# A change to a kernel

A Trainium2 kernel in raw Bass. Each change is traced through the code before it is run; then its result is given, and at the end why.

## The inputs

The reference program's inputs, by name, type and shape:

~~~text
x: float32 [8, 256, 128]
ctx_1024: float32 [8, 64, 128]
mask_BxSxS2_bk0: bool [8, 256, 64]
L0_xattn_ln1_g: float32 [128]
L0_xattn_ln1_b: float32 [128]
L0_xattn_ln2_g: float32 [128]
L0_xattn_ln2_b: float32 [128]
L0_xattn_ln3_g: float32 [128]
L0_xattn_ln3_b: float32 [128]
L0_xattn_a1_wq: float32 [128, 128]
L0_xattn_a1_wk: float32 [128, 128]
L0_xattn_a1_wv: float32 [128, 128]
L0_xattn_a1_wo: float32 [128, 128]
L0_xattn_a1_bo: float32 [128]
L0_xattn_a2_wq: float32 [128, 128]
L0_xattn_a2_wk: float32 [128, 128]
L0_xattn_a2_wv: float32 [128, 128]
L0_xattn_a2_wo: float32 [128, 128]
L0_xattn_a2_bo: float32 [128]
L0_xattn_ff_w1: float32 [128, 1024]
L0_xattn_ff_b1: float32 [1024]
L0_xattn_ff_w2: float32 [512, 128]
L0_xattn_ff_b2: float32 [128]
L0_xattn_d_q1: float32 [1]
L0_xattn_d_k1: float32 [1]
L0_xattn_d_v1: float32 [1]
L0_xattn_d_w1: float32 [1]
L0_xattn_d_q2: float32 [1]
L0_xattn_d_k2: float32 [1]
L0_xattn_d_v2: float32 [1]
L0_xattn_d_w2: float32 [1]
L1_xattn_qn_w: float32 [128]
L1_xattn_qn_b: float32 [128]
L1_xattn_cn_w: float32 [128]
L1_xattn_cn_b: float32 [128]
L1_xattn_n2_w: float32 [128]
L1_xattn_n2_b: float32 [128]
L1_xattn_q_w: float32 [128, 128]
L1_xattn_kv_w: float32 [128, 256]
L1_xattn_proj_w: float32 [128, 128]
L1_xattn_proj_b: float32 [128]
L1_xattn_fc1_w: float32 [128, 512]
L1_xattn_fc1_b: float32 [512]
L1_xattn_fc2_w: float32 [512, 128]
L1_xattn_fc2_b: float32 [128]
L2_xattn_W_qkv: float32 [384, 128]
L2_xattn_b_qkv: float32 [384]
L2_xattn_W_o: float32 [128, 128]
L2_xattn_b_o: float32 [128]
L2_xattn_ln_gamma: float32 [128]
L2_xattn_ln_beta: float32 [128]
L3_xattn_sa_wq: float32 [128, 128]
L3_xattn_sa_bq: float32 [128]
L3_xattn_sa_wk: float32 [128, 128]
L3_xattn_sa_bk: float32 [128]
L3_xattn_sa_wv: float32 [128, 128]
L3_xattn_sa_bv: float32 [128]
L3_xattn_sa_wo: float32 [128, 128]
L3_xattn_sa_bo: float32 [128]
L3_xattn_ca_wq: float32 [128, 128]
L3_xattn_ca_bq: float32 [128]
L3_xattn_ca_wk: float32 [128, 128]
L3_xattn_ca_bk: float32 [128]
L3_xattn_ca_wv: float32 [128, 128]
L3_xattn_ca_bv: float32 [128]
L3_xattn_ca_wo: float32 [128, 128]
L3_xattn_ca_bo: float32 [128]
L3_xattn_ln1_g: float32 [128]
L3_xattn_ln1_b: float32 [128]
L3_xattn_ln2_g: float32 [128]
L3_xattn_ln2_b: float32 [128]
L3_xattn_ln3_g: float32 [128]
L3_xattn_ln3_b: float32 [128]
L3_xattn_router_w: float32 [128, 8]
L3_xattn_router_b: float32 [8]
L3_xattn_e_w1: float32 [8, 128, 512]
L3_xattn_e_b1: float32 [8, 512]
L3_xattn_e_w2: float32 [8, 512, 128]
L3_xattn_e_b2: float32 [8, 128]
~~~

## The kernel

This version passes the check below. Parts that the changes do not touch are left out, as marked.

~~~python
from collections import Counter
from contextlib import ExitStack
import numpy as np
import concourse.bass as bass
from concourse import mybir
F32 = mybir.dt.float32
BF16 = mybir.dt.bfloat16
F16 = mybir.dt.float16
U8 = mybir.dt.uint8
I8 = mybir.dt.int8
ALU = mybir.AluOpType
ACT = mybir.ActivationFunctionType
AX = mybir.AxisListType
P = 128
NBATCH = 8
SEQ = 256
CTX = 64
D = 128
H = 16
# ... lines 20 to 29 left out
WEIGHT_SCALE = 64.0
# ... lines 31 to 33 left out
class Attention:
    def __init__(self, name, over_self, norm="pre", bias=True):
        self.name, self.over_self = name, over_self
# ... lines 37 to 41 left out
        self.units = NBATCH * self.per_batch
        self.steps = 2 * self.per_batch
        self.table, n, m, s = {}, 0, 0, 0
        for p in range(self.first, self.last + 1):
            for t in range(self.steps):
                for j, items in enumerate(self.rounds[t % self.per_batch]):
# ... lines 48 to 57 left out
    def batch(self, p, t, kind):
        return 2 * p + (t - self.delay.get(kind, 0)) // self.per_batch + self.ahead[kind]
# ... lines 60 to 64 left out
    def round(self, p, t, j):
        if t < 0:
            p, t = p - 1, t + self.steps
        if j >= len(self.rounds[t % self.per_batch]):
# ... lines 69 to 74 left out
    def rounds_before(self, p, t):
        if t < 0:
            p, t = p - 1, t + self.steps
        if isinstance(p, int):
            return 1 + self.ordinal(max((at[0] for key, at in self.table.items() if key < (p, t, 0)), default=-1))
        t = next(x for x in range(t, self.steps) if self.rounds[x % self.per_batch])
        return self.round(p, t, 0)[0]
# ... lines 82 to 109 left out
class QuantAttention(Attention):
# ... lines 111 to 114 left out
    def shape(self):
        self.heads = UNIT // self.keys
        self.per_batch = 2 * H // self.heads
# ... lines 118 to 156 left out
LAYERS = [
# ... lines 158 to 179 left out
BIASED = 8
HI_BY_VECTOR = 1
STEPS = ["q1", "k1", "v1", "w1", "q2", "k2", "v2", "w2"]
def counts(layer):
# ... lines 184 to 186 left out
                 chunk_turned=NCHUNK, chunk_hT=NCHUNK, up=n, act=n, down=n if layer.experts > 1 else NCHUNK,
                 taken=NCHUNK * layer.experts)
        if layer.norm == "post":
            c["x_scaled"] = NBATCH
        if layer.gated:
            c["gated"] = n
        if layer.experts > 1:
            c.update(hT_part=2 * NCHUNK, u_hi=n // 4, split=n, chain=NCHUNK * layer.chain, routed=NCHUNK * 3, route_exp=NCHUNK * 2, logits=NCHUNK * 3)
        return c
    if isinstance(layer, CrossAttention):
        c = dict(t_done=NBATCH, q_done=NBATCH, g_done=NBATCH, hT_made=NBATCH, q_hi=NBATCH, q_lo=NBATCH, x_added=NBATCH,
                 x_based=NBATCH, scored=2 * layer.HALVES, scored_t=2 * layer.HALVES, context_out=NBATCH,
                 valued=2 * NBATCH, den_ready=NBATCH, context_ready=NBATCH, ctx_done=3, ctx_hi=1, ctx_lo=1,
                 ctx_keyed=1, ctx_keyed_v=1, ctx_valued=2)
        for name in ("maxed", "max_hi", "max_split", "max_turned", "max_landed", "exped"):
            c[name] = layer.HALVES
        if layer.norm != "none":
            for name in ("bn", "stats", "eps_added", "rstd", "z"):
                c[name] = NBATCH
        if layer.norm == "post":
            c["x_scaled"] = NBATCH
        c["shifted"] = NBATCH if layer.norm != "none" else 2
        return c
    if isinstance(layer, SelfAttention):
        n, banks = layer.UNITS, layer.UNITS * layer.banks
        c = dict(scored=banks, maxed=banks, scored_t=banks, exped=banks, max_scaled=n, max_hi=n, max_split=n,
                 max_turned=n, max_landed=n, valued=n, keyed=n, keyed_v=n)
        for name in ("t_done", "qk_done", "v_done", "g_done", "hT_made", "qk_hi", "qk_lo", "v_made", "x_added", "x_based",
                     "bn", "stats", "eps_added", "rstd", "shifted", "z", "x_scaled", "context_out", "den_ready",
                     "context_ready"):
            c[name] = NBATCH
        return c
    n = layer.units
# ... lines 220 to 226 stand in the diff
TOTAL, BASE = Counter(), []
for _layer in LAYERS:
    BASE.append(Counter(TOTAL))
    for _name, _count in counts(_layer).items():
        TOTAL[_name] += _count
SEMAPHORES = list(TOTAL)
def following(index):
    return (LAYERS[index + 1], BASE[index + 1]) if index + 1 < len(LAYERS) else None
A1, A2 = LAYERS[0], LAYERS[1]
JOINED = [(A1, A1.last, 0), (A2, -1, 1), (A1, A1.last, 1), (A2, -1, 2), (A1, A1.last, 2), (A2, -1, 3)]
JOINED += [x for t in range(4) for x in ((A1, A1.last, 3 + t), (A2, 0, t))]
LAST_ROUND = (A1.last, 6)
F0 = LAYERS[2]
TAIL = [(A2, 4, 0), (A2, 4, 1), (F0, 0, None), (A2, 4, 2), (F0, 0, 0), (A2, 4, 3), (F0, 0, 1), (A2, 5, 0), (F0, 0, 2),
        (A2, 5, 1), (F0, 0, 3)]
TURN_BEFORE = (4, 3)
A2.early = sum(key[:2] < (0, 3) for key in A2.table)
A1.late = (A1.table[(*LAST_ROUND, 0)][0], A2.early)
assert A1.late[0] == A1.total[0] - 1
F0, X1, F1, X2, SA, CA, MOE = LAYERS[2:]
def run_of(layer, first, last):
    return [(layer, n) for n in range(first, last + 1)]
def chunk_of(layer, c, *others):
    plan = []
    for k in range(layer.tiles):
        plan += [(layer, (c, k))] + [x for at, x in others if at == k]
    return plan + [(layer, (c, "end"))] + [x for at, x in others if at == "end"]
def context_of(layer):
    return [(layer, (name,)) for name in ("keys", "values0", "values1", "last")]
PLAN = [(F0, (0, "end"))] + chunk_of(F0, 1)
PLAN += chunk_of(F0, 2, *zip((0, 1, 2, 3), [(X1, ("norm",)), (X1, ("normed",))] + context_of(X1)[:2]))
PLAN += chunk_of(F0, 3, *zip((0, 1, 2, 2, 3, 3), context_of(X1)[2:] + run_of(X1, -4, -1)))
PLAN += run_of(X1, 0, 17) + [(F1, (0, "turn"))]
# ... lines 260 to 276 left out
LAST_ON_SECOND = _last[1][0]
# ... lines 278 to 281 left out
def live(index, count=NBATCH):
    return not isinstance(index, int) or 0 <= index < count
def wait(eng, sem, value):
    if not isinstance(value, int) or value > 0:
        eng.wait_ge(sem, value)
# ... lines 287 to 293 left out
    after = following(LAYERS.index(L))
# ... lines 295 to 297 left out
def build(nc, ins, out):
    with ExitStack() as ctx:
# ... lines 300 to 303 left out
        X = sb("X", [P, NBATCH, 2, D])
# ... lines 305 to 312 left out
        score_scale = sb("score_scale", [P, 2])
        neg_scale = sb("neg_scale", [P, 2])
        out_scale = sb("out_scale", [P, 2])
        ident = sb("ident", [P, P])
        ident16 = sb("ident16", [P, P], F16)
# ... lines 318 to 369 left out
        neg_raw = sb("neg_raw", [P, 4, H])
        neg_max = sb("neg_max", [P, 4, H])
# ... lines 372 to 405 left out
        TP = [bank("turned0"), bank("turned1")]
        CO = bank("context")
        RD = bank("rounds")
        S = {n: ctx.enter_context(nc.semaphore("s_" + n)) for n in SEMAPHORES}
# ... lines 410 to 433 left out
        RDS = [RD, TP[1]]
# ... lines 435 to 438 left out
        def wait_for_bank(eng, L, kind, x):
            before = ROUND[L.name, kind, x][1]
            if before:
                name, count = evicted(before)
                eng.wait_ge(S[name], count)
# ... lines 444 to 453 left out
        LOADS = {
            "x": [(X[:, 0:2, :, :], x_in[:, 0:2])],
# ... lines 456 to 459 left out
            "x_rest": [(X[:, 2:NBATCH, :, :], x_in[:, 2:NBATCH])],
# ... lines 461 to 479 left out
        def _(sp):
            for name in LOAD_ORDER:
                for dst, src in LOADS[name]:
                    sp.dma_start(dst, src).then_inc(loaded[name], 16)
            index = [L.name for L in LAYERS].index("sa")
            L, B = LAYERS[index], BASE[index]
            for n in range(L.UNITS):
                b, u = n // QUADS, n % QUADS
                src = slice(32 * u, 32 * u + 32)
                if u == 0:
                    sp.wait_ge(S["qk_lo"], B["qk_lo"] + b + 1)
                if n in (0, QUADS):
                    sp.wait_ge(S["scored_t"], B["scored_t"] - (8 if n == 0 else 0))
                if n >= QUADS:
                    sp.wait_ge(S["keyed"], B["keyed"] + n - QUADS + 1)
                    sp.wait_ge(S["keyed_v"], B["keyed_v"] + n - QUADS + 1)
                    sp.wait_ge(stacked[u], STACK * b)
                if n >= 2 * QUADS:
                    sp.wait_ge(S["scored_t"], B["scored_t"] + L.banks * (n - 2 * QUADS + 1))
                for x, part in enumerate((0, 1, 0)):
                    sp.dma_start(KS[32 * x:32 * x + 32, u, :], qk_parts[src, b % 2, 1, part, :]).then_inc(stacked[u], 16)
                for x, part in enumerate((0, 0, 1)):
                    sp.dma_start(QS[32 * x:32 * x + 32, b % 2, u, :], qk_parts[src, b % 2, 0, part, :])\
                      .then_inc(stacked[u], 16)
            out_v = out.rearrange("b (t p) d -> p b t d", p=P)
            with sp.Fori(0, NBATCH // 2) as i:
                for u in range(2):
                    b = 2 * i + u
                    sp.wait_ge(fin["done"], b + 1)
                    sp.dma_start(out_v[:, b, :, :], final[:, u, :, :]).then_inc(fin["stored"], 16)
            sp.wait_ge(fin["stored"], 16 * NBATCH)
        @block.tensor
        def _(pe):
            def quant_scores(L, B, p, t):
                n, u, b = L.steps * p + t, t % L.per_batch, t // L.per_batch % 2
                if not live(n, L.units):
# ... lines 516 to 522 stand in the diff
                tile = P * (u // 4 if L.over_self else u)
                dst = SC[t % 2]
                if L.over_self:
                    group = slice(32 * (u % 4), 32 * (u % 4) + 32)
                    for h in (0, 512):
                        if h:
                            wait(pe, S["exped"], B["exped"] + n - 1)
                        last = pe.matmul(dst[:, h:h + 512], QS[group, b, 0, tile:tile + P], KBD[group, b, h:h + 512],
                                         start=True, stop=True)
                else:
                    for g in range(2):
                        group = slice(64 * g, 64 * g + 64)
                        if g:
                            wait(pe, S["subbed"], B["subbed"] + n - 1)
                        last = pe.matmul(dst[:, 512 * g:512 * g + 512], QS[group, b, 0, tile:tile + P],
                                         KBD[group, b, 0:8 * CTX], start=True, stop=True)
                last.then_inc(S["scored"], 1)
            def quant_turn(L, B, p, t):
                t -= L.lag
                n, ring = L.steps * p + t, t % 4
                if not live(n, L.units):
                    return
                made = "normed" if L.over_self else "rounded"
                wait(pe, S[made], B[made] + n + 1)
                wait(pe, S["landed"], B["landed"] + n - 1)
                dst = TP[t % 2][:, :].bitcast(F16)
# ... lines 549 to 554 stand in the diff
                if not live(n, L.units):
                    return
                wait(pe, S["landed"], B["landed"] + n + 1)
                if u == 0:
                    wait(pe, S["context_out"], B["context_out"] + L.batch(p, t, "M"))
                    if not L.over_self:
                        wait(pe, S["v_cast"], B["v_cast"] + L.batch(p, t, "M") + 1)
                src, at = PT16[:, t % 2, :], P * (u // 4 if L.over_self else u)
                for j in range(2):
                    for g in range(4):
                        c = 256 * g + P * j
                        value = V16[:, b, j, 4 * g + u % 4, :] if L.over_self else VC16[:, b, 2 * g + j, :]
                        last = pe.matmul(CO[32 * g:32 * g + 32, at:at + P], value, src[:, c:c + P],
                                         start=(j == 0 and (u % 4 == 0 or not L.over_self)),
                                         stop=(j == 1 and (u % 4 == 3 or not L.over_self)), skip_group_check=True)
                last.then_inc(S["valued"], 1)
            def query_scores(L, B, n, k):
                if not live(n, L.UNITS):
                    return
                u, b = n % QUADS, n // QUADS
                if k == 0:
                    pe.wait_ge(stacked[u], STACK * (b + 1))
                    pe.wait_ge(S["keyed"], B["keyed"] + n + 1)
                    pe.wait_ge(S["keyed_v"], B["keyed_v"] + n + 1)
                m = L.banks * n + k
                dst = SQ[m % 2]
                wait(pe, S["maxed"], B["maxed"] + max(m - 1, 0))
                keys = KBD[0:96, b % 2, UNIT * u:UNIT * u + UNIT].rearrange("p (g k) -> p g k", g=4)
                i, heads, kn = (0, slice(0, 4), P) if k == 0 else (1, slice(2 * k - 2, 2 * k), SEQ)
                view = dst.rearrange("p (g k) -> p g k", k=kn)
                pe.matmul(view, QS[0:96, b % 2, u, P * i:P * i + P], keys[:, heads, 0:kn], start=True, stop=False,
                          skip_group_check=True)
                pe.matmul(view[:, :, kn - P:kn], ident_b[:, :], causal_b[:, 0, None, :].to_broadcast([P, 512 // kn, P]),
                          start=False, stop=True, skip_group_check=True).then_inc(S["scored"], 1)
            def turn_halves(L, B, n):
# ... lines 590 to 593 left out
                for i in range(2):
                    last = pe.transpose(TP[0][:, :].bitcast(F16)[:, P * i:P * i + P], max_halves[:, n % 2, i, :],
                                        ident16[:, :])
                last.then_inc(S["max_turned"], 1)
            def turn_parts(L, B, n, ring):
# ... lines 599 to 602 left out
                for i in range(2):
                    last = pe.transpose(TP[0][:, :].bitcast(BF16)[:, P * i:P * i + P], max_parts[:, ring, i, :],
                                        ident_b[:, :])
                last.then_inc(S["max_turned"], 1)
            def key_scores(L, B, n, k):
# ... lines 608 to 614 left out
                kt, heads, qn = (0, range(2 * k, 2 * k + 2), SEQ) if k < 2 else (1, range(4), P)
                view = SK[m % 2].rearrange("p (g q) -> p g q", q=qn)
                for i, g in enumerate(heads):
# ... lines 618 to 620 left out
                pe.matmul(view[:, :, 0:P], ident_b[:, :], causal_b[:, 1, None, :].to_broadcast([P, 512 // qn, P]),
# ... lines 622 to 670 left out
            def half_scores(L, B, n):
                if not live(n, L.HALVES):
                    return
                b, a, ring = n // 2, n % 2, n // 2 % 4
# ... lines 675 to 684 left out
                wait(pe, S["maxed"], B["maxed"] + n)
                if L.masked:
                    for x in range(2):
                        pe.matmul(SQ[x].rearrange("p (i g k) -> p i g k", i=2, g=QUADS), ident_b[:, :],
                                  mask_b[:, b, :, None, :].to_broadcast([P, 2, QUADS, CTX]), start=True, stop=False,
                                  skip_group_check=True)
                for i in range(2):
                    for part, (q, k) in enumerate(((0, 0), (0, 1), (1, 0))):
                        for x in range(2):
                            group = slice(32 * (2 * a + x), 32 * (2 * a + x) + 32)
                            last = pe.matmul(SQ[x][:, 256 * i:256 * i + 256], q_parts[group, ring, q, P * i:P * i + P],
# ... lines 696 to 700 left out
            def half_keys(L, B, n):
                if not live(n, L.HALVES):
                    return
                b, a, ring = n // 2, n % 2, n // 2 % 4
# ... lines 705 to 707 left out
                if L.masked:
                    for x in range(2):
                        pe.matmul(SK[x].rearrange("p (j q) -> p j q", j=2), ident_b[:, :],
                                  maskT_b[:, b, None, :].to_broadcast([P, 2, SEQ]), start=True, stop=False,
                                  skip_group_check=True)
                for j in range(2):
                    for part, (q, k) in enumerate(((0, 0), (0, 1), (1, 0))):
                        for x in range(2):
                            group = slice(32 * (2 * a + x), 32 * (2 * a + x) + 32)
                            pe.matmul(SK[x][:, 256 * j:256 * j + 256],
                                      KCTX[group, b, k, 2 * j:2 * j + 2, :].rearrange("p g k -> p (g k)"),
                                      q_parts[group, ring, q, :], start=(not L.masked and j == 0 and part == 0),
# ... lines 720 to 741 left out
            def cross_round(L, B, kind, x):
# ... lines 743 to 746 left out
                if kind == "T":
# ... lines 748 to 751 left out
                    for i in range(2):
                        src = X[:, x, i, :] if L.norm == "none" else z[:, x % 2, i, :]
# ... lines 754 to 807 left out
            def round_of(L, B, p, t, j):
# ... lines 809 to 811 left out
                wait(pe, S["round_free"], B["round_free"] + at[0])
                bank = RD
                items = [x for x in L.rounds[t % L.per_batch][j] if live(L.batch(p, t, x[0][0]))]
# ... lines 815 to 822 left out
                        wait(pe, S["context_out"], B["context_out"] + batch + 1)
                        for i in range(2):
                            last = pe.matmul(dst[:, P * i:P * i + P], context[:, b, P * i:P * i + P], w(L.name + "_o"),
                                             start=True, stop=True)
                    elif kind == "V" and L.over_self:
                        for i in range(2):
                            last = pe.matmul(dst[:, P * i:P * i + P], hT[:, b, P * i:P * i + P], w(L.name + "_v"),
                                             start=True, stop=True)
                    elif kind == "V":
                        last = pe.matmul(dst[:, 0:P], ctxT[:, batch, :, :].rearrange("p a k -> p (a k)"),
                                         w(L.name + "_v"), start=True, stop=True)
                    elif kind[0] == "Q" or L.over_self:
                        weight = by_unit[:, "QK".index(kind[0]), :] if L.name == "a1" else w(f"{L.name}_{kind[0].lower()}")
                        last = pe.matmul(dst, weight, hT[:, b, :], start=True, stop=True)
                    else:
                        last = pe.matmul(dst[:, 0:CTX], w(L.name + "_k"), ctxT[:, batch, 0, :], start=True, stop=True)
                last.then_inc(S["round_done"], 1)
            BANK_READERS = ("exped", "maxed", "subbed", "landed", "max_landed", "context_out", "round_free", "act",
                            "hT_made", "q_lo", "qk_lo", "v_made", "x_added", "ctx_lo", "ctx_valued", "gated", "taken", "chunk_hT", "routed")
            def early_chunk(L, c, k):
                B = BASE[LAYERS.index(L)]
                if k is None:
                    pe.wait_ge(S["round_free"], B["round_free"] - 2)
                    chunk_turn(L, B, c)
                    return
                up(L, B, c, k)
                if k > 0:
                    down(L, B, c, k - 1)
            def quant_step(L, p, t):
                if L is F0:
                    early_chunk(L, p, t)
                    return
                if L is A2 and isinstance(p, int) and (p, t) == TURN_BEFORE:
# ... lines 856 to 861 stand in the diff
                quant_values(L, B, p, t)
                if n_rounds > 1:
                    round_of(L, B, p, t, 1)
            def attention(L, B):
                L.run_quant(pe, quant_step)
            def chunk_turn(L, B, c):
                wait(pe, S["z"], B["z"] + 2 * c + 2)
                if isinstance(c, int) and (L.name, "C", c) in ROUND:
                    wait_for_bank(pe, L, "C", c)
                else:
                    wait(pe, S["chunk_hT"], B["chunk_hT"] + c)
                dst = bank_of(L, "C", c)
                for i in range(4):
                    last = pe.transpose(dst[:, P * i:P * i + P], z[:, i // 2, i % 2, :], ident[:, :])
                last.then_inc(S["chunk_turned"], 1)
            def up(L, B, c, k):
                n = L.tiles * c + k
                dst, h = SC[k % 2], hT[:, :, :].rearrange("p a k -> p (a k)")
                if k == 0:
                    wait(pe, S["chunk_hT"], B["chunk_hT"] + c + 1)
                wait(pe, S["act"], B["act"] + n - 1)
                if L is F1 and c == 0 and k < 2:
                    pe.wait_ge(S["exped" if k else "maxed"], B["exped" if k else "maxed"])
                if L.gated:
                    wait(pe, S["gated"], B["gated"] + n - 1)
                    if isinstance(c, int) and (c, k) in ((0, 0), (0, 1)):
                        pe.wait_ge(S["exped"], B["exped"] + k - 1)
                    pe.matmul(dst[:, 512:1024], ff0_up[:, FF + P * k:FF + P * k + P], h, start=True, stop=True)
                    last = pe.matmul(dst[:, 0:512], ff0_up[:, P * k:P * k + P], h, start=True, stop=True)
                else:
                    last = pe.matmul(dst[:, 0:512], ff1_up[:, P * k:P * k + P], h, start=True, stop=True)
                last.then_inc(S["up"], 1)
            def down(L, B, c, k):
# ... lines 895 to 902 left out
                for i in range(4):
                    last = pe.matmul(TP[0][:, P * i:P * i + P], U[:, k % 2, P * i:P * i + P], weight[:, k, :],
# ... lines 905 to 928 left out
            def experts(L, B):
# ... lines 930 to 940 left out
                def down(c, k):
# ... lines 942 to 945 left out
                    if isinstance(c, int) and (c, k) == (0, 4):
                        name, count = evicted(LAST_ON_SECOND)
                        pe.wait_ge(S[name], count)
# ... lines 949 to 952 left out
                    for i in range(4):
                        dst = TP[e % 2][:, P * i:P * i + P]
# ... lines 955 to 994 left out
                def head(c, k):
# ... lines 996 to 1001 left out
                    if k == "first":
                        pe.wait_ge(weights_split, 6 * EXPERTS)
                        pe.wait_ge(S["maxed"], B["maxed"])
                        pe.wait_ge(S["exped"], B["exped"])
                        up(c, 0)
                        up(c, 1)
                for layer, step in HEAD:
                    if layer is L:
                        head(*step)
                    else:
                        plan_step(layer, step)
                chunk(0, True)
                with pe.Fori(1, NCHUNK - 1) as c:
                    chunk(c, True)
                chunk(NCHUNK - 1, False)
            pe.wait_ge(loaded["a"], N_LOADS["a"])
            pe.wait_ge(setup_v, V_SETUP)
            pe.wait_ge(regrouped, 1)
            for i, L in enumerate((A1, A2)):
                if L is A2:
                    pe.wait_ge(loaded["b"], N_LOADS["b"])
                    pe.wait_ge(loaded["ff"], N_LOADS["ff"])
                attention(L, BASE[i])
            for s in BANK_READERS:
                if s != "chunk_hT":
                    wait(pe, S[s], BASE[2][s])
            for L, step in PLAN:
                plan_step(L, step)
            experts(MOE, BASE[-1])
        @block.scalar
        def _(act):
            def quant_exps(L, B, p, t):
                n, ring = L.steps * p + t, t % 4
                if not live(n, L.units):
# ... lines 1036 to 1043 stand in the diff
                                          bias=neg_max[:, ring, h:h + 1], scale=scale,
                                          accum_out=row_sum[:, ring, h:h + 1])
                    if h == (1 if L.over_self else BIASED - 1):
                        last.then_inc(S["exped_half"], 1)
                if not L.over_self:
                    act.wait_ge(S["subbed"], B["subbed"] + n + 1)
                    rest = E[:, ring, CTX * BIASED:]
                    last = act.activation(rest, rest, ACT.Exp, scale=scale)
                last.then_inc(S["exped"], 1)
            def land_halves(L, B, n):
                if not live(n, L.UNITS):
                    return
                act.wait_ge(S["max_turned"], B["max_turned"] + n + 1)
                wait(act, S["scored_t"], B["scored_t"] + L.banks * (n - 2 * QUADS + 1))
                act.activation(QS[96:P, n // QUADS % 2, n % QUADS, :], TP[0][96:P, :].bitcast(F16)[:, 0:SEQ], ACT.Copy)\
                   .then_inc(S["max_landed"], 1)
            def exps(L, B, n, k):
                if not live(n, L.UNITS):
                    return
                m = L.banks * n + k
                act.wait_ge(S["scored_t"], B["scored_t"] + m + 1)
                if k == 0:
                    wait(act, S["valued"], B["valued"] + n - 1)
                act.activation(PT[:, n % 2, 512 * k:512 * k + 512], SK[m % 2], ACT.Exp).then_inc(S["exped"], 1)
            def parts_hi(L, B, x):
                if not live(x):
                    return
                src = bank_of(L, "QK", x)
                act.wait_ge(S["qk_done"], B["qk_done"] + x + 1)
                if x >= 2:
                    for u in range(QUADS):
                        act.wait_ge(stacked[u], STACK * (x - 1))
                for i in range(2):
                    last = act.activation(qk_parts[:, x % 2, i, 0, :], src[:, SEQ * i:SEQ * i + SEQ], ACT.Identity,
# ... lines 1078 to 1093 left out
            def context_hi(L, B):
# ... lines 1095 to 1103 left out
                else:
                    ins_ = act.activation(dst, src, ACT.Copy)
                ins_.then_inc(S["ctx_hi"], 1)
            def make_masks():
                act.wait_ge(loaded["b"], N_LOADS["b"])
                act.activation(maskT_b[:, :, :].rearrange("p b q -> p (b q)"), maskT_u8.rearrange("p b q -> p (b q)"),
                               ACT.Copy, scale=MASKED)
                act.activation(mask_b[:, :, :, :].rearrange("p b t k -> p (b t k)"),
                               mask_u8.rearrange("p b t k -> p (b t k)"), ACT.Copy, scale=MASKED).then_inc(masks_made, 1)
            def queries_hi(L, B, x):
# ... lines 1114 to 1121 left out
                else:
                    ins_ = act.activation(dst, src, ACT.Copy)
                ins_.then_inc(S["q_hi"], 1)
            def take_turned(L, B, x):
# ... lines 1126 to 1129 left out
                if L.norm == "none":
                    ins_ = act.activation(dst, src, ACT.Copy)
                else:
                    ins_ = act.activation(dst, src, ACT.Identity, bias=col(L.name + "_b"), scale=col(L.name + "_g"))
                ins_.then_inc(S["hT_made"], 1)
            def half_land(L, B, n):
# ... lines 1136 to 1139 left out
                act.activation(max_in[:, n % 2, :], TP[0][:, :].bitcast(BF16)[:, 0:SEQ], ACT.Copy)\
# ... lines 1141 to 1149 left out
            def cross_take_context(L, B, x):
# ... lines 1151 to 1154 left out
                act.activation(raw_context[:, x % 2, :], CO[:, :], ACT.Copy).then_inc(S["context_out"], 1)
            def cross_normed(L, B, x):
# ... lines 1157 to 1164 left out
                for i in range(2):
                    last = act.activation(z[:, x % 2, i, :], X[:, y, i, :], ACT.Identity, bias=shift[:, x % 2, i:i + 1],
                                          scale=rstd[:, x % 2, i:i + 1])
# ... lines 1168 to 1180 left out
            def round_off(L, B, p, t):
                n, ring = L.steps * p + t - 2, (t - 2) % 4
# ... lines 1183 to 1186 left out
                act.activation(E16[:, ring, :], E[:, ring, :], ACT.Copy, bias=HALF).then_inc(S["rounded"], 1)
            def quant_take_context(L, B, p, t):
                if (t - L.lag - 1) % L.per_batch:
# ... lines 1190 to 1193 left out
                act.wait_ge(S["valued"], B["valued"] + L.per_batch * (batch + 1))
                scale = out_scale[:, 0:1] if L.name == "a1" else out_scale[:, 1:2]
                act.activation(context[:, b, :], CO[:, 0:SEQ], ACT.Copy, scale=scale).then_inc(S["context_out"], 1)
            def cross_casts(L, B, p, t):
                at = L.round(p, t, 0)
                batch, b = L.batch(p, t, "Q"), L.batch(0, t, "Q") % 2
                if live(batch):
                    act.wait_ge(S["round_free"], B["round_free"] + at[0] + 1)
                    act.activation(QS[:, b, 0, :], q8[:, at[3], 0:SEQ], ACT.Copy).then_inc(S["q_cast"], 1)
                at = L.round(p, t, 1)
                batch, b = L.batch(p, t, "V"), L.batch(0, t, "V") % 2
                if live(batch):
                    act.wait_ge(S["round_free"], B["round_free"] + at[0] + 1)
                    wait(act, S["valued"], B["valued"] + L.per_batch * (batch - 1))
                    src = q8[:, at[3], 0:P].rearrange("p (g m a c) -> p g m a c", g=4, m=2, a=2)
                    for i in range(2):
# ... lines 1210 to 1212 left out
                        last = act.activation(dst, src[rows_, :, :, i, :], ACT.Copy)
                    last.then_inc(S["v_cast"], 1)
            def quant_step(L, p, t):
# ... lines 1216 to 1223 left out
                if not L.over_self and t % L.per_batch == 0:
# ... lines 1225 to 1250 left out
            def experts(L, B):
# ... lines 1252 to 1254 left out
                def chunk(c):
                    for k in range(L.tiles):
# ... lines 1257 to 1260 left out
                        last = act.activation(U_full[:, k % 4, :], banks[k % 4], ACT.Gelu, bias=bias,
                                              scale=1 / WEIGHT_SCALE)
                        if k % 4 != HI_BY_VECTOR:
                            last = act.activation(U_parts[:, k % 4, 0, :], banks[k % 4], ACT.Gelu, bias=bias,
                                                  scale=1 / WEIGHT_SCALE)
                        last.then_inc(S["act"], 1)
                chunk(0)
                with act.Fori(1, NCHUNK) as c:
                    chunk(c)
            act.wait_ge(setup_v, V_SETUP)
            for i, L in enumerate((A1, A2)):
                if L is A2:
                    act.wait_ge(loaded["ff"], N_LOADS["ff"])
                attention(L, BASE[i])
            for L, step in PLAN + HEAD:
                plan_step(L, step)
            experts(MOE, BASE[-1])
        @block.vector
        def _(dve):
            def norm_stats(B, batch, b, name="bn", name2="stats", sems=S):
                for i in range(2):
                    last = dve.bn_stats(bn[:, b, i, :], X[:, batch, i, :])
                last.then_inc(sems[name], 1)
                wait_apart(dve, sems[name], B[name] + batch + 1, dve_order)
                for i in range(2):
                    last = dve.bn_aggr(mv[:, b, i, :], bn[:, b, i, :])
                last.then_inc(sems[name2], 1)
            def norm_apply(B, batch, b, sems=S, z=z):
                wait(dve, sems["rstd"], B["rstd"] + batch + 1)
                for i in range(2):
                    last = dve.tensor_scalar(z[:, b, i, :], X[:, batch, i, :], mv[:, b, i, 0:1], rstd[:, b, i:i + 1],
                                             ALU.subtract, ALU.mult)
                last.then_inc(sems["z"], 1)
            def quant_maxima(L, B, p, t):
                n, ring = L.steps * p + t, t % 4
                if not live(n, L.units):
# ... lines 1297 to 1308 stand in the diff
                                      ALU.subtract).then_inc(S["subbed"], 1)
            def maxima(L, B, n, k):
                if not live(n, L.UNITS):
                    return
                m, ring = L.banks * n + k, n % 2
                if k == 0:
                    wait(dve, S["max_split"], B["max_split"] + n - 1)
                dve.wait_ge(S["scored"], B["scored"] + m + 1)
                if k == 0:
                    dst, src = neg_quad[:, ring, 0, :], SQ[m % 2].rearrange("p (h k) -> p h k", k=P)
                else:
                    dst, src = neg_quad[:, ring, 1, 2 * k - 2:2 * k], SQ[m % 2].rearrange("p (h k) -> p h k", k=SEQ)
                dve.tensor_reduce(dst, src, AX.X, ALU.max, negate=True).then_inc(S["maxed"], 1)
            def invert_sums(L, B, p, t):
                n, pair, ring = L.steps * p + t - 2, L.steps // 2 * p + (t - 2) // 2, slice((t - 2) % 4, (t - 2) % 4 + 2)
                if t % 2 or not live(n, L.units):
                    return
                dve.wait_ge(S["exped"], B["exped"] + n + 2)
                sums = row_sum[:, ring, 0:L.heads]
                if not L.over_self:
                    dve.tensor_reduce(row_sum[:, ring, BIASED:], E[:, ring, CTX * BIASED:].rearrange(
                        "p r (h k) -> p r h k", k=CTX), AX.X, ALU.add).then_inc(S["row_summed"], 1)
                    dve.wait_ge(S["row_summed"], B["row_summed"] + pair + 1)
                i = STEPS.index("w1" if L.name == "a1" else "w2")
                dve.tensor_scalar(row_sum_w[:, ring, 0:L.heads], sums, steps[:, i:i + 1], None, ALU.mult)\
                   .then_inc(S["raw_sum"], 1)
                dve.wait_ge(S["raw_sum"], B["raw_sum"] + pair + 1)
                dve.reciprocal(inv_sum[:, ring, 0:L.heads], row_sum_w[:, ring, 0:L.heads]).then_inc(S["summed"], 1)
            def quant_land(L, B, p, t):
                t -= L.lag
                n, ring = L.steps * p + t, t % 2
                if not live(n, L.units):
                    return
                wait(dve, S["valued"], B["valued"] + n - 1)
                dve.wait_ge(S["turned"], B["turned"] + n + 1)
                dve.tensor_scalar(PT16[:, ring, :], TP[t % 2][:, :].bitcast(F16), HALF + QMAX, -HALF, ALU.min,
                                  ALU.add).then_inc(S["landed"], 1)
            def round_of(L, B, p, t, j):
# ... lines 1347 to 1351 left out
                items = [x for x in L.rounds[t % L.per_batch][j] if live(L.batch(p, t, x[0][0]))]
# ... lines 1353 to 1358 left out
                if items[0][0] == "Q0":
                    int_items(L, B, bank, items, p, t, h, m).then_inc(S["round_free"], 1)
                    return
                for kind, c in items:
# ... lines 1363 to 1366 left out
                    elif kind == "G":
                        dve.wait_ge(S["x_based"], B["x_based"] + batch + 1)
                        x = X[:, batch, :, :]
                        last = dve.tensor_tensor(x, bank[:, c:c + SEQ].rearrange("p (t d) -> p t d", t=2), x, ALU.add)
                    else:
                        if not L.over_self:
                            wait(dve, S["q_cast"], B["q_cast"] + min(batch + 2, NBATCH))
                        else:
                            wait(dve, S["valued"], B["valued"] + L.per_batch * (batch - 1))
                        last = value_item(L, bank, c, b, h, part)
                last.then_inc(S["round_free"], 1)
            def int_items(L, B, bank, items, p, t, h, m):
                for kind, c in items if L.over_self else items[::-1]:
                    i = STEPS.index(kind[0].lower() + L.name[1])
                    nk = SEQ if kind == "Q0" or L.over_self else CTX
                    if kind == "K0":
                        wait(dve, S["keyed"], B["keyed"] + L.batch(p, t, "K"))
# ... lines 1384 to 1461 left out
            def context_values(L, B, half):
# ... lines 1463 to 1467 left out
                for a in range(2):
                    rows_ = slice(CTX * a, CTX * a + CTX)
                    for m in range(2):
                        to, at = dst[rows_, :, :, m, m, a, :], src[rows_, :, :, m, a, :]
                        if L.bias:
                            last = dve.tensor_tensor(to, at, bias[rows_, None, :, m, a, :].to_broadcast([CTX, 4, 4, DH]),
# ... lines 1474 to 1477 left out
            def half_max(L, B, n):
# ... lines 1479 to 1482 left out
                dve.tensor_reduce(neg_half[:, n % 2, :, :, :].rearrange("p x i g -> p (x i g)"),
                                  SC[0][:, :].rearrange("p (h k) -> p h k", k=CTX), AX.X, ALU.max, negate=True)\
                    .then_inc(S["maxed"], 1)
# ... lines 1486 to 1497 left out
            def add_to_x(L, B, x):
# ... lines 1499 to 1503 left out
                dve.tensor_tensor(X[:, x, :, :], src, X[:, x, :, :], ALU.add).then_inc(S["x_added"], 1)
# ... lines 1505 to 1592 left out
            def quant_step(L, p, t):
# ... lines 1594 to 1596 left out
                i, o = LAYERS.index(L), t % L.per_batch
# ... lines 1598 to 1609 left out
                for j in range(len(L.rounds[t % L.per_batch])):
# ... lines 1611 to 1625 left out
            def take(L, B, c):
# ... lines 1627 to 1629 left out
                dve.tensor_tensor(x, TP[0][:, :], x, ALU.add).then_inc(S["taken"], 1)
            def chunk_of_x(c):
                batches = slice(2 * c, 2 * c + 2) if isinstance(c, int) else bass.ds(2 * c, 2)
                return X[:, batches, :, :].rearrange("p b t d -> p (b t d)")
# ... lines 1634 to 1648 left out
            def experts(L, B):
# ... lines 1650 to 1668 left out
                def take(c, e):
# ... lines 1670 to 1674 left out
                    for i in range(4):
                        xi = x[:, P * i:P * i + P]
                        last = dve.scalar_tensor_tensor(xi, TP[e % 2][:, P * i:P * i + P], combine_down[:, i, e:e + 1],
# ... lines 1678 to 1715 left out
                def routing(c, part):
# ... lines 1717 to 1723 left out
                    def wide(i):
                        return route_s[:, i, :, None].to_broadcast([P, 4, EXPERTS])
                    TT, TR = dve.tensor_tensor, dve.tensor_reduce
                    if part == 0:
                        dve.wait_ge(S["logits"], 3 * c + 1)
                        link(TT(v(0), CO[:, 0:4 * EXPERTS].rearrange("p (t e) -> p t e", e=EXPERTS),
                                router_b[:, None, :].to_broadcast([P, 4, EXPERTS]), ALU.add))
                        link(TR(route_s[:, 0, :], v(0), AX.X, ALU.max))
                        link(TT(v(1), v(0), wide(0), ALU.subtract))
                        assert done[0] == EXP1
                    if part == 1:
                        dve.wait_ge(S["route_exp"], 2 * c + 1)
                        link(TR(route_s[:, 1, :], v(2), AX.X, ALU.add))
                        link(dve.reciprocal(route_s[:, 2, :], route_s[:, 1, :]))
                        link(TT(v(3), v(2), wide(2), ALU.mult))
                        link(TR(route_s[:, 3, :], v(3), AX.X, ALU.max))
                    if part == 2:
                        link(TT(v(4), v(3), wide(3), ALU.is_equal))
                        link(TT(v(5), v(4), ranks[:, :, :], ALU.mult))
                        link(TR(route_s[:, 7, :], v(5), AX.X, ALU.max))
                        link(TT(v(8), ranks[:, :, :], wide(7), ALU.is_equal))
                    if part == 3:
                        link(dve.scalar_tensor_tensor(v(7), v(8), -2.0, v(3), ALU.mult, ALU.add))
                        link(TR(route_s[:, 6, :], v(7), AX.X, ALU.max))
                        link(TT(v(4), v(7), wide(6), ALU.is_equal))
                    if part == 4:
                        link(TT(v(5), v(4), ranks[:, :, :], ALU.mult))
                        link(TR(route_s[:, 7, :], v(5), AX.X, ALU.max))
# ... lines 1752 to 1791 left out
            def setup():
# ... lines 1793 to 1811 left out
                link(dve.tensor_tensor(score_scale[:, :], pair[:, :, 0], pair[:, :, 1], ALU.mult))
                link(dve.tensor_scalar(neg_scale[:, :], score_scale[:, :], -SCALE, None, ALU.mult))
                link(dve.tensor_scalar(score_scale[:, :], score_scale[:, :], SCALE, None, ALU.mult))
                link(dve.tensor_tensor(out_scale[:, :], pair[:, :, 2], pair[:, :, 3], ALU.mult))
                link(dve.tensor_copy(ident16[:, :], ident[:, :]))
# ... lines 1817 to 1819 left out
            def setup_float(part):
# ... lines 1821 to 1830 left out
                if part == 1:
                    link(dve.tensor_copy(causal_b[:, :, :], causal_f[:, :, :]))
                    link(dve.tensor_reduce(key_pair[:, :], ident[:, 96:P].rearrange("p (g r) -> p r g", g=QUADS)[:, 0:2, :],
                                           AX.X, ALU.add))
                    link(dve.tensor_tensor(key_max[:, :], key_pair[:, 0:1], key_pair[:, 1:2], ALU.add))
                    link(dve.tensor_scalar(key_max[:, :], key_max[:, :], MAX_SCALE, None, ALU.mult))
                    link(dve.tensor_copy(KS[:, :, :].rearrange("p u k -> p (u k)"),
                                         key_max[:, :].to_broadcast([P, QUADS * SEQ])))
                    link(dve.tensor_reduce(part_rows[:, :], ident[:, :].rearrange("p (q r) -> p r q", q=QUADS)[:, 0:8, :],
                                           AX.X, ALU.add))
                    link(dve.tensor_tensor(half_rows[:, :], part_rows[:, 0:QUADS], part_rows[:, QUADS:], ALU.add))
                    link(dve.tensor_copy(cross_sel[:, :, :].rearrange("p j (e k) -> p (j e) k", e=2),
                                         half_rows[:, :, None].to_broadcast([P, QUADS, CTX])))
# ... lines 1844 to 1866 left out
            for i, L in enumerate((A1, A2)):
# ... lines 1868 to 1870 left out
            wait(dve, S["round_free"], BASE[2]["round_free"])
# ... lines 1872 to 1875 left out
        def _(pool):
# ... lines 1877 to 1881 left out
            def base(L, B, batch, b):
                wait_apart(pool, S["z"], B["z"] + batch + 1, pool_order)
                x = X[:, batch, :, :]
                if L.norm == "post":
                    pool.tensor_tensor(x, z[:, b, :, :], row(L.name + "_g")[:, None, :].to_broadcast([P, 2, D]),
# ... lines 1887 to 1891 left out
                pool.tensor_tensor(x, x, row(name)[:, None, :].to_broadcast([P, 2, D]), ALU.add)\
                    .then_inc(S["x_based"], 1)
            def split_halves(L, B, n):
                if not live(n, L.UNITS):
                    return
                pool.wait_ge(S["maxed"], B["maxed"] + L.banks * (n + 1))
# ... lines 1898 to 1906 left out
            def quad_keys(L, B, n):
# ... lines 1908 to 1916 left out
                last.then_inc(S["keyed"], 1)
# ... lines 1918 to 1925 left out
            def normalise(L, B, p, t):
                n, pair, ring = L.steps * p + t - 2, L.steps // 2 * p + (t - 2) // 2, (t - 2) % 4
# ... lines 1928 to 1930 left out
                if L.over_self:
                    if live(n - 4, L.units):
                        wait_apart(pool, S["turned"], B["turned"] + n - 3, pool_order)
                    for h in range(L.heads):
                        last = pool.tensor_scalar(E16[:, ring, SEQ * h:SEQ * h + SEQ], E[:, ring, SEQ * h:SEQ * h + SEQ],
                                                  inv_sum[:, ring, h:h + 1], HALF, ALU.mult, ALU.add)
                else:
                    e = E[:, ring, :].rearrange("p (h k) -> p h k", h=H)
                    last = pool.tensor_tensor(e, e, inv_sum[:, ring, :, None].to_broadcast([P, H, CTX]), ALU.mult)
                last.then_inc(S["normed"], 1)
            def keys(L, B, p, t):
                if t % L.per_batch:
# ... lines 1943 to 1952 left out
                last.then_inc(S["keyed"], 1)
# ... lines 1954 to 1959 left out
            def half_split(L, B, n):
                if not live(n, L.HALVES):
                    return
                pool.wait_ge(S["maxed"], B["maxed"] + n + 1)
# ... lines 1964 to 1980 left out
            def cross_base(L, B, x):
                if L.norm == "none" and live(x):
                    pool.wait_ge(S["t_done"], B["t_done"] + x + 1)
                    pool.tensor_tensor(X[:, x, :, :], X[:, x, :, :], row(L.name + "_o")[:, None, :].to_broadcast([P, 2, D]),
# ... lines 1985 to 2002 left out
            def quant_step(L, p, t):
                if L is F0:
                    return
                i, o = LAYERS.index(L), t % L.per_batch
# ... lines 2007 to 2033 left out
            def finish(i):
                for u in range(2):
                    inverse_std(Counter(), 2 * i + u, u, "stats", "eps", fin)
                for u in range(2):
# ... lines 2038 to 2041 left out
                    pool.tensor_tensor(final[:, u, :, :], final_z[:, u, :, :], row("out_g")[:, None, :].to_broadcast([P, 2, D]),
                                       ALU.mult).then_inc(fin["scaled"], 1)
                    pool.wait_ge(fin["scaled"], b + 3)
                    pool.tensor_tensor(final[:, u, :, :], final[:, u, :, :],
                                       row("out_b")[:, None, :].to_broadcast([P, 2, D]), ALU.add).then_inc(fin["done"], 1)
# ... lines 2047 to 2104 left out
            def regroup():
                pool.wait_ge(loaded["a"], N_LOADS["a"])
                for i, name in enumerate(("a1_q", "a1_k")):
                    heads = w(name).rearrange("p (i g d) -> p g i d", i=4, g=4)
                    last = pool.tensor_copy(by_unit[:, i, :].rearrange("p (g i d) -> p g i d", g=4, i=4), heads)
# ... lines 2110 to 2115 left out
            for i, L in enumerate((A1, A2)):
# ... lines 2117 to 2190 left out
~~~

## The check

Each version is built for the chip and then run in the instruction-level simulator with its race detector on. The run must end, and the outputs must be finite and agree with the reference within bounds. A version can fail by a data race, a semaphore race, a deadlock, NaN or inf, wrong values, a read of memory that it has not written, or a refusal by the build. The simulator fills memory that was never written with NaN and refuses most reads of bytes that still belong to an earlier tile. The race detector takes semaphore waits and drains, with what follows from them, as order. Queue order serves between TensorE's matmuls and transposes, except in the row-tile case below; on another engine it does not order a compute instruction's write after an earlier compute instruction's read, whatever the distance. It also counts as data races, when nothing orders them, two engines on one PSUM bank and 32-partition quadrant, reads included; two matmuls from different row tiles of one tiling mode into one bank and quadrant; and two Pool instructions in which different Q7 cores both read or both write the same 16 partitions, the cores being counted from each operand's start partition. A wait on an engine's compute instruction covers its earlier compute instructions. Most reads of SBUF or PSUM bytes last written under another tensor's name are refused, padding included.

## Change 1, to the kernel above

~~~diff
--- before.py
+++ after.py
@@ -220,7 +220,8 @@
     c = dict(round_done=layer.total[0], round_free=layer.total[0], part=layer.total[1],
              bn=NBATCH, stats=NBATCH, eps_added=NBATCH, rstd=NBATCH, z=NBATCH, x_based=NBATCH, context_out=NBATCH)
     c.update(scored=n, maxed=n, exped=n, raw_sum=n // 2, summed=n // 2, normed=n, turned=n, landed=n, valued=n,
-             keyed=NBATCH, raw_max=n, exped_half=n)
+             keyed=NBATCH, exped_half=n)
+    c["scaled_max" if layer.over_self else "raw_max"] = n
     if not layer.over_self:
         c.update(subbed=n, row_summed=n // 2, rounded=n, q_cast=NBATCH, v_cast=NBATCH)
     return c
@@ -516,7 +517,7 @@
                     return
                 wait(pe, S["exped_half"], B["exped_half"] + n - 1)
                 if u == 0:
-                    wait(pe, S["round_free"], B["round_free"] + L.rounds_before(p, t))
+                    wait(pe, S["round_free"], B["round_free"] + L.rounds_before(p, t - L.per_batch + 1))
                     wait(pe, S["keyed"], B["keyed"] + L.batch(p, t, "M") + 1)
                     if not L.over_self:
                         wait(pe, S["q_cast"], B["q_cast"] + L.batch(p, t, "M") + 1)
@@ -549,6 +550,10 @@
                 for k in range(8):
                     last = pe.transpose(dst[:, P * k:P * k + P], E16[:, ring, P * k:P * k + P], ident16[:, :])
                 last.then_inc(S["turned"], 1)
+            def keep_clock(t, count):
+                for i in range(count):
+                    pe.matmul(TP[t % 2][:, :], ident16[:, :], ident16[:, None, :].to_broadcast([P, 4, P]), start=True,
+                              stop=True)
             def quant_values(L, B, p, t):
                 t -= L.lag + 1
                 n, u, b = L.steps * p + t, t % L.per_batch, t // L.per_batch % 2
@@ -856,6 +861,8 @@
                     pe.wait_ge(S["chunk_hT"], 1)
                 B, n_rounds = BASE[LAYERS.index(L)], len(L.rounds[t % L.per_batch])
                 quant_scores(L, B, p, t)
+                if L is A1:
+                    keep_clock(t, 2 if n_rounds > 0 else 4)
                 if n_rounds > 0:
                     round_of(L, B, p, t, 0)
                 quant_turn(L, B, p, t)
@@ -1036,8 +1043,13 @@
                     return
                 scale = score_scale[:, 0:1] if L.name == "a1" else score_scale[:, 1:2]
                 act.wait_ge(S["maxed"], B["maxed"] + n + 1)
+                if L.over_self:
+                    act.activation(neg_max[:, ring, 0:L.heads], neg_raw[:, ring, 0:L.heads], ACT.Copy, scale=score_scale[:, 0:1])\
+                       .then_inc(S["scaled_max"], 1)
                 used = "normed" if L.over_self else "rounded"
                 wait(act, S[used], B[used] + n - 3)
+                if L.over_self:
+                    act.wait_ge(S["scaled_max"], B["scaled_max"] + n + 1)
                 for h in range(L.heads if L.over_self else BIASED):
                     head = slice(L.keys * h, L.keys * h + L.keys)
                     last = act.activation(E[:, ring, head], SC[t % 2][:, head], ACT.Exp,
@@ -1297,12 +1309,14 @@
                     return
                 src = SC[t % 2][:, :].rearrange("p (h k) -> p h k", k=L.keys)
                 dve.wait_ge(S["scored"], B["scored"] + n + 1)
-                dve.tensor_reduce(neg_raw[:, ring, 0:L.heads], src, AX.X, ALU.max).then_inc(S["raw_max"], 1)
-                dve.wait_ge(S["raw_max"], B["raw_max"] + n + 1)
-                biased, layer = (L.heads, 0) if L.over_self else (BIASED, 1)
-                dve.tensor_scalar(neg_max[:, ring, 0:biased], neg_raw[:, ring, 0:biased],
-                                  neg_scale[:, layer:layer + 1], None, ALU.mult).then_inc(S["maxed"], 1)
-                if not L.over_self:
+                if L.over_self:
+                    dve.tensor_reduce(neg_raw[:, ring, 0:L.heads], src, AX.X, ALU.max, negate=True)\
+                       .then_inc(S["maxed"], 1)
+                else:
+                    dve.tensor_reduce(neg_raw[:, ring, 0:L.heads], src, AX.X, ALU.max).then_inc(S["raw_max"], 1)
+                    dve.wait_ge(S["raw_max"], B["raw_max"] + n + 1)
+                    dve.tensor_scalar(neg_max[:, ring, 0:BIASED], neg_raw[:, ring, 0:BIASED], neg_scale[:, 1:2], None,
+                                      ALU.mult).then_inc(S["maxed"], 1)
                     wait(dve, S["rounded"], B["rounded"] + n - 3)
                     dve.tensor_tensor(E[:, ring, CTX * BIASED:].rearrange("p (h k) -> p h k", k=CTX), src[:, BIASED:, :],
                                       neg_raw[:, ring, BIASED:, None].to_broadcast([P, H - BIASED, CTX]),
~~~

### Trace

1. The hunks in the diff's order.
- Counts: `raw_max` stays for A2 only. A1 gets `scaled_max`, 64 counts.
- `quant_scores`: the `round_free` wait at `u == 0` uses step `t - L.per_batch + 1` instead of `t`. For A1 it guards reads of QS.
- `keep_clock`: new matmuls from `ident16` into `TP[t % 2]`, [128,512] fp32, one bank.
- `quant_step` (PE): A1 issues 2 or 4 of them after the scores and before round 0, the turn and the values.
- `quant_exps`: for A1 ScalarE writes `neg_max[:, ring, 0:4]` from `neg_raw` times `score_scale[:, 0:1]`, increments `scaled_max`, and waits for it.
- `quant_maxima`: A1 does one negated reduce and increments `maxed`. A2 keeps both operations.

2. Counts. A1 has heads = 4 (UNIT 1024 over 256 keys), per_batch 8, 64 units. A2 has heads 16, per_batch 2, 16 units. BASE[1]["raw_max"] is now 0, and A1 no longer increments it. A2's wait `B["raw_max"] + n + 1` therefore runs 1 to 16 and is met by A2's own reduces. `scaled_max` is incremented once per live A1 unit and waited at n + 1 by the same engine, after the increment. No other printed line waits on either name. One semaphore is added. No deadlock follows.

3. Value of the bias. Before: max times (-SCALE·prod). After: (-max) times (SCALE·prod), since `score_scale` is finished with `SCALE` in `setup`. The products are equal, including for a negative factor. Column 0 is A1's, matching `scale` in the exponentials. ScalarE waits `setup_v` before attention. A Copy with a [P,1] scale pointer already exists in `quant_take_context`, and `negate=True` on a max reduce in `maxima`. Both operands are SBUF, so the placement is legal.

4. Read after write on ScalarE. Does the exponential read `neg_max` stale? `act.wait_ge(S["scaled_max"], B["scaled_max"] + n + 1)` stands between the Copy and the loop. For n = 0 it waits 1, for n = 63 it waits 64. The Trainium skill warns of stale per-partition scalars without such a semaphore, and here it exists. Closed.

5. Overwriting `neg_max`. ScalarE writes ring n % 4, last read by its own exponentials of n - 4, and queue order alone is not enough. The Copy follows `maxed >= n + 1`. That reduce follows `scored >= n + 1`, and the second half of those scores waits `exped >= n - 1`, so exponentials through n - 2 have finished. For n = 4, `exped >= 3` covers unit 0. For n = 63, 62 covers unit 59. Closed.

6. Overwriting `neg_raw`. VectorE writes ring n % 4 after `scored` of n, hence after `exped >= n - 1`. The Copy of n - 4 stands earlier on ScalarE than the exponentials of n - 2, so it is covered. At the handover A2's unit 0 writes ring 0, whose last A1 user is unit 60. Its scores wait `exped_half >= 64 - 1`, so unit 62's first exponentials and everything before them are done. Unit 3 of A2 uses A1 unit 63's ring and waits `exped_half >= 66`. Both rings are ordered, and so is the change of writer of `neg_max` from ScalarE to VectorE.

7. Score bank. In A1 VectorE's only read of SC for unit n is now the reduce, whose completion is `maxed`. ScalarE reads SC after `maxed >= n + 1`, so the two do not meet in the bank. PE's rewrite two units later waits the exponentials. Closed.

8. The weaker `round_free` wait. Can QS still be unwritten? For A1 at t = 8 the bound moves from rounds before step 8 to rounds before step 1. PE itself, in `round_of`, waits `round_free >= at[0]` before each round, so when it reaches u == 0 every earlier round except the last is already known free. Only that last round lost its wait.
If it is the Q/K round: `int_items` takes A1's items in their given order, with Q0 first in the list by the `items[0][0] == "Q0"` test. `keyed` of this batch is still waited. Pool's `keys` must take K's result. The lines of the rounds table and Pool's wait are left out, so this closes on printed order only in part.
For A2 the items are reversed, K then Q, but PE waits `q_cast >= batch + 1`. ScalarE's cast, which writes QS there, waits `round_free >= at[0] + 1`. That one closes fully.
The index t - 7 is negative for t = 0, and `rounds_before` maps it to (p - 1, 9), which is an in-range step.

9. `keep_clock` operands. lhsT `ident16` is [128,128] fp16, rhs is a broadcast of 4 × 128 = 512 columns, and the output is 512 fp32 = 2 KiB, exactly one bank. `ident16` is written in `setup`, and PE waits `setup_v`. The output is two-dimensional and rhs three-dimensional with equal element counts. The Trainium skill does not say that the dimension counts must agree.

10. Is `TP[t % 2]` free? At global step s the matmuls write TP[s % 2]. The turn of unit s - lag uses TP[(s - lag) % 2].
With even lag the bank last held unit s - lag - 2. PE's `quant_values` of step s - 1 handled exactly that unit and waited `landed >= (s - lag - 2) + 1`, so VectorE's read has finished. With lag 4 at s = 6, unit 0 is in TP[0], and step 5 waited landed 1. At s = 32, unit 26 was waited at step 31. The subsequent eight transposes cover all 2048 bytes, so no identity data is left for `quant_land`.
With odd lag the bank would hold unit s - lag - 1, turned in step s - 1, and nothing would wait for its landing. That would be a race and destroyed data.

11. The lag is set in a line left out. Printed bounds: A1's last step is (4, 6), global 70, and A2's last is step 21. The last values come at 64 + lag and 16 + lag, the context copy one step later, then the projection. Lag 4 for A1 gives a copy at 69, one step before the last step. This supports an even A1 lag but does not prove it.

12. The joined tail. `keep_clock` runs for A1 at (4,0) to (4,6). The last A1 values wait, at (4, lag), covers landed 64. The list ends with (A1,4,6), then (A2,0,3). A2's unit 0 is turned at t = lag. With lag at least 3 that comes after every `keep_clock`, so no A2 data is overwritten. `round_off` works on t - 2, so 3 is the natural minimum. A2's first turn rewrites TP on the same PE queue, which the check accepts.

13. Row tiles: A1 scores use 32-row groups but write SC. `keep_clock` is full-array into TP, so different row tiles do not share a bank.

14. Weighing. The ScalarE scaling chain closes by `scaled_max` and `exped`. The riskiest new access is the unguarded write to `TP[t % 2]`, closed by `wait(pe, S["landed"], B["landed"] + n + 1)` of the preceding step's `quant_values` if A1's lag is even, as the schedule's end suggests. If that failed, the first result would be a data race on TP. The second risk is the weaker `round_free` wait, which `q_cast` carries for A2 and which closes only in part for A1. The forecast is a pass.

Verdict before the run: it passes the check (chance of passing: 77 in 100).

### Result

The version passed the check. It also gave the right result on a Trainium2 chip.

## Why change 1 passed

A near version deadlocked:

~~~text
DeadlockException: Deadlock detected!
simulate(): machine quiescent with 32 timeline(s) still parked — deadlock:
  core 0 I-11735: parked on SemWait { wait: SyncWait { sync_type: semaphore, id: 120, ant_name: Some("s_raw_max"), wait_mode: sem_ge_imm, wait_value: Some(65), wait_reg: None }, receive_overhead_ns: 7 }
  core 0 I-14840: parked on SemWait { wait: SyncWait { sync_type: semaphore, id: 102, ant_name: Some("s_part"), wait_mode: sem_ge_imm, wait_value: Some(26), wait_reg: None }, receive_overhead_ns: 35 }
[cut]
~~~

From that version to this one:

~~~diff
--- before.py
+++ after.py
@@ -221,7 +221,6 @@
              bn=NBATCH, stats=NBATCH, eps_added=NBATCH, rstd=NBATCH, z=NBATCH, x_based=NBATCH, context_out=NBATCH)
     c.update(scored=n, maxed=n, exped=n, raw_sum=n // 2, summed=n // 2, normed=n, turned=n, landed=n, valued=n,
-             keyed=NBATCH, raw_max=n, exped_half=n)
-    if layer.over_self:
-        c["scaled_max"] = n
+             keyed=NBATCH, exped_half=n)
+    c["scaled_max" if layer.over_self else "raw_max"] = n
     if not layer.over_self:
         c.update(subbed=n, row_summed=n // 2, rounded=n, q_cast=NBATCH, v_cast=NBATCH)
~~~

The easiest place to break is the count table. `counts` fills `TOTAL`, and `BASE` for A2 is the sum of what A1 is said to increment. After this change A1's `quant_maxima` increments only `maxed`; the reduce that incremented `raw_max` runs for A2 alone. The line `c["scaled_max" if layer.over_self else "raw_max"] = n` therefore drops `raw_max` from A1's counts. A2's base is 0, and `dve.wait_ge(S["raw_max"], B["raw_max"] + n + 1)` asks for 1 to 16, each met by the reduce just before it.

The near version kept `raw_max=n` for both layers. A1 has 64 units, so A2's first wait became 64 + 0 + 1 = 65, while that unit's own reduce had raised the semaphore only to 1. The message shows exactly this: `s_raw_max` parked on `wait_value: Some(65)`. VectorE could go no further. The wait for `s_part` at 26 is likely a consequence; the message does not link the two.

In the kernel before the change both layers incremented `raw_max`, so a base of 64 was correct. The deciding rule is from the code: a layer's count must equal its increments. `scaled_max` keeps it too, with 64 increments and waits of 1 to 64 on ScalarE.

The trace in hindsight. The forecast was right. Step 2 decided it: it set A2's `raw_max` base to 0 and its waits to 1 to 16, which is what the near version got wrong.

Step 8 leaves the A1 part of the weaker `round_free` wait half closed, because the rounds table and Pool's wait are left out. Steps 10 and 11 rest on an even A1 lag inferred from the end of the schedule, and the "natural minimum" of step 12 is a guess. The pass shows that the race detector found no unordered access in either place. It does not print the lag.

To carry over. When a change stops one layer from incrementing a semaphore that a later layer also uses, check that the earlier layer's declared count goes too, and recompute the later layer's first wait against its own first increment.
